# A change to a kernel

A Trainium2 kernel in raw Bass. Each change is traced through the code before it is run; then its result is given, and at the end why.

## The inputs

From the reference program:

~~~python
kernel_name = 'mk_adaln_attn_ffn_d1_seqx_r8_363b51'
~~~

The reference program's inputs, by name, type and shape:

~~~text
x: float32 [128, 32, 256]
itok_B_1_198: int32 [128]
itok_B_0_6: int32 [128]
L0_cond_weights: float32 [200, 32, 32]
L0_attn_W_qkv: float32 [8192, 256]
L0_attn_W_z: float32 [4096, 256]
L0_attn_W_b: float32 [32, 256]
L0_attn_W_a: float32 [32, 256]
L0_attn_conv_w: float32 [8192, 1, 4]
L0_attn_dt_bias: float32 [32]
L0_attn_A_log: float32 [32]
L0_attn_norm_w: float32 [128]
L0_attn_W_out: float32 [256, 4096]
L0_cond2_W: float32 [256, 256]
L0_cond2_A: float32 [8, 16, 256]
L0_cond2_Bm: float32 [8, 256, 16]
L0_cond2_scalings: float32 [8]
L0_ffn_W1: float32 [1024, 256]
L0_ffn_W2: float32 [256, 1024]
L0_ffn_W3: float32 [1024, 256]
~~~

## The kernel

This version passes the check below. Parts that the changes do not touch are left out, as marked.

~~~python
from contextlib import ExitStack
import numpy as np
import concourse.bass as bass
from concourse import mybir
F32 = mybir.dt.float32
F32R = mybir.dt.float32r
I32 = mybir.dt.int32
U32 = mybir.dt.uint32
ALU = mybir.AluOpType
ACT = mybir.ActivationFunctionType
P = 128
B, T, HID = 128, 32, 256
NTOK = B * T
QB = P // T
NQUAD = NTOK // P
CH = 512
NCH = NTOK // CH
QC = CH // P
BC = CH // T
KH = HID // P
NKH, NVH, HD, TAPS = 16, 32, 128, 4
NV = NVH // NKH
# ... lines 23 to 28 left out
AHEAD = 4
EARLY = 2 * NCH + AHEAD
def build_program(nc, x, itok_set, itok_ad, cond_w, w_qk, w_vz, w_o, w_ab, gate_col, norm_w,
                  lora_w, lora_a, lora_b, scal_col, ad_col, w1, w3, w2, had, ident_in, out):
    with ExitStack() as ctx:
        def sb(name, shape, dt=F32):
            return ctx.enter_context(nc.sbuf_tensor(name, shape, dt))
        def sem(name):
# ... lines 37 to 40 left out
        gates_d = nc.dram_tensor("gates_d", [2 * NVH, NTOK], F32, kind="Internal").ap()
        cums_d = nc.dram_tensor("cums_d", [NVH, NTOK], F32, kind="Internal").ap()
        xhi = sb("xhi", [P, KH, NTOK], F32R)
        xlo = sb("xlo", [P, KH, NTOK], F32R)
        acc = sb("acc", [P, NQUAD, HID])
        mixbuf = sb("mixbuf", [P, 8192], F32R)
        solve = sb("solve", [P, T * RW + 2 * NV * T * T])
        mixf = mixbuf[:, :].bitcast(F32)
        mixT = mixf.rearrange("p (v q t) -> p v q t", v=NV, q=NQUAD)
# ... lines 50 to 53 left out
        mix = solve[:, X0:X0 + NV * T * T].rearrange("p (v s t) -> p v s t", v=NV, s=T)
        step_tmp = sb("step_tmp", [P, NV * T * T // 4])
        beta_k_scale = step_tmp[:, 0:NV * T].rearrange("p (v t) -> p v t", v=NV)
        inv_norm = sb("inv_norm", [P, 2, T])
        gk = sb("gk", [P, 2, NV, T])
        beta_out_scale = gk[:, 1]
        ident = sb("ident", [P, P])
        ones = sb("ones", [P, 1])
        half = sb("half", [P, T // 2])
        wqk_in = sb("wqk_in", [P, 4 * P + 8])
# ... lines 64 to 69 stand in the diff
        taps_v = sb("taps_v", [P, NV, TAPS])
        wo_in = sb("wo_in", [P, NV * HID])
        wo_hi = sb("wo_hi", [P, NV, HID], F32R)
        wo_lo = sb("wo_lo", [P, NV, HID], F32R)
        nw = sb("nw", [P, 1])
        conv = sb("conv", [P, 2, CH])
        qkT = sb("qkT", [P, 2, 2, CH])
        y_halves = sb("y_halves", [P, 2, 2, CH], F32R)
        y_hi, y_lo = ([y_halves[:, h, p, :] for p in range(2)] for h in range(2))
        sqq = sb("sqq", [P, CH])
        rows = sb("rows", [P, 2, QC, RW])
        up_0 = qkT[:, 0, 0, :]
        vtok = sb("vtok", [P, CH])
        gateT = sb("gateT", [P, CH])
        conv_half = sb("conv_half", [P, CH])
        ysq = sb("ysq", [P, CH])
        ms = sb("ms", [P, 2, QC])
        rstd = sb("rstd", [P, 2, QC])
        small = sb("small", [P, 8])
        gate_cols = sb("gate_cols", [P, 2])
        idx = sb("idx", [P, 2], I32)
# ... lines 91 to 94 left out
        psRv = psR[:, 0:QC * RW].rearrange("p (q c) -> p q c", c=RW)
        ps_sums = psR[:, QC * RW:QC * RW + QC]
# ... lines 97 to 101 left out
        ld_idx, ld_gath, st_gath, ld_cw, ld_const = map(sem, (
            "ld_idx", "ld_gath", "st_gath", "ld_cw", "ld_const"))
        ld_xs = [sem(f"ld_x_chunk{g}") for g in range(NCH)]
        st_prods = [sem("st_prods_even"), sem("st_prods_odd")]
        zero_cw, cond_mm, cond_hi, cond_lo, gate_mm, gate_ev, wab_split = map(sem, (
            "zero_cw", "cond_mm", "cond_hi", "cond_lo", "gate_mm", "gate_ev", "wab_split"))
        betas_act, st_betas, dve_steps = map(sem, ("betas_act", "st_betas", "dve_steps"))
        g_act, g_abs, g_soft, g_cums, st_cums, consts_set, zero_mix, mask_set = map(sem, (
            "g_act", "g_abs", "g_soft", "g_cums", "st_cums", "consts_set", "zero_mix", "mask_set"))
        ld_wqk, ld_wvz, ld_wo, wqk_high, wvz_high, wqk_ready, wvz_ready = map(sem, (
            "ld_wqk", "ld_wvz", "ld_wo", "wqk_high", "wvz_high", "wqk_ready", "wvz_ready"))
        q_mm, k_mm, q_tap, k_tap, q_conv, k_conv, q_ready, k_ready, qk_chain = map(sem, (
            "q_mm", "k_mm", "q_tap", "k_tap", "q_conv", "k_conv", "q_ready", "k_ready", "qk_chain"))
        q_sq, prod_mm, rows_ev, ld_prods = map(sem, ("q_sq", "prod_mm", "rows_ev", "ld_prods"))
        ld_cums, ld_betas, diff_ready, diff_chain, dec_ready, solve_chain, mix_ready, st_mix, ld_mix = map(sem, (
            "ld_cums", "ld_betas", "diff_ready", "diff_chain", "dec_ready", "solve_chain", "mix_ready", "st_mix", "ld_mix"))
        v_mm, z_mm, v_tap, v_chain, v_conv, v_tr, v_tok, z_ready = map(sem, (
            "v_mm", "z_mm", "v_tap", "v_chain", "v_conv", "v_tr", "v_tok", "z_ready"))
# ... lines 120 to 126 stand in the diff
        x1_copy, x1_tr, x1_high, x1_low, xa_mm, xa_f, xa_high, xa_low, h_mm, h_high, h_low = map(sem, (
            "x1_copy", "x1_tr", "x1_high", "x1_low", "xa_mm", "xa_f", "xa_high", "xa_low", "h_mm", "h_high", "h_low"))
        up_mm, lin_mm, up_act, hid_f, hid_high, hid_low, ff_mm, ff_add, st_out = map(sem, (
            "up_mm", "lin_mm", "up_act", "hid_f", "hid_high", "hid_low", "ff_mm", "ff_add", "st_out"))
        cw_blk = solve[:, 0:NQUAD * P].rearrange("p (q d) -> p q d", d=P)
        gath = solve[:, 4096:4096 + T * T]
        cw = solve[:, 5120:5120 + NQUAD * T].rearrange("p (q d) -> p q d", d=T)
        GG = NCH // 2
        graw = solve[:, E0:E0 + GG * CH]
        gtmp = solve[:, X0:X0 + GG * CH]
        first_of = mixf[:, 0:GG * CH]
        AB = 2 * NVH
        wab_in = wvz_in[:, 0:KH * 3 * AB].rearrange("p (k n) -> p k n", k=KH)
# ... lines 140 to 145 stand in the diff
        w2_in = solve[:, 4096:6144].rearrange("p (j o) -> p j o", j=FT)
        lw_in = wqk_in[:, 0:KH * HID].rearrange("p (k o) -> p k o", k=KH)
        la_in = step_tmp[:, 0:HID].rearrange("p (k o) -> p k o", k=KH)
        lb_in = step_tmp[:, HID:2 * HID]
        hads = wo_in[:, 0:P]
        halves = [xh[:, :, :].rearrange("p k n -> p (k n)") for xh in (xhi, xlo)]
        w1h, w2h, w3h, lah, lbh, x1h, xah = ([h[:, a:b] for h in halves] for a, b in (
            (0, 2048), (2048, 4096), (4096, 6144), (6144, 6400), (6400, 6656), (6656, 7680), (7680, 8192)))
        lwh = [w[:, :, :].rearrange("p a b -> p (a b)") for w in (wqk_hi, wqk_lo)]
# ... lines 155 to 160 left out
        x1c = wvz_in[:, 0:QC * HID].rearrange("p (q h) -> p q h", q=QC)
# ... lines 162 to 169 left out
        waits_stood = sem("waits_stood")
        STEPS = T - 1
        EXP_SLOT = 1
        N_POW = 4
        BEFORE_CAUSE = -1000.0
        FIRST_SPLIT = 18
        BEFORE_STEPS = 1 + N_POW + 2 + 2 + 2 + 2 + 2
        N_PARTS = BEFORE_STEPS + 2 * STEPS + 1
        split_below = {0: FIRST_SPLIT}
        def periods():
            for i in range(NKH):
                n_qk = NCH if i < NKH - 3 else NCH - AHEAD if i == NKH - 3 else 0
# ... lines 182 to 192 left out
        def leave(eng, v0, heads, r):
# ... lines 194 to 197 left out
            rows_ = mix[:, vs, 0:r, r:T]
            return (lambda: eng.tensor_tensor(tmp, dec[:, vs, 0:r, r].unsqueeze(3).broadcast_to([P, heads, r, n]),
                                              mix[:, vs, r, r:T].unsqueeze(2).broadcast_to([P, heads, r, n]), ALU.mult),
                    lambda: eng.tensor_tensor(rows_, rows_, tmp, ALU.subtract))
        TH = T // 2
        prods_kq = prods[:, :, 0:2 * T].rearrange("p s (a t) -> p s a t", a=2)
        def region(h):
            return slice(h * TH, (h + 1) * TH), slice(h * TH, T), T - h * TH
        def start_at_one(eng, *sems):
            for s in sems:
                eng.sem_inc(s, 1)
        def alone(eng):
            eng.sem_inc(waits_stood, 1)
        block = ctx.enter_context(nc.Block())
        @block.sync
        def _(sp):
            xq = x.rearrange("(g q b) c h -> g (b c) q h", q=QC, b=QB)
            def load_x(g):
# ... lines 216 to 228 stand in the diff
            sp.dma_start(wvz_in[:, 0:KH * 3 * AB], w_ab).then_inc(ld_const, 16)
            sp.wait_ge(wqk_ready, 2)
            sp.dma_start(wqk_in[:, :], w_qk[1]).then_inc(ld_wqk, 16)
            sp.wait_ge(wab_split, 1)
            sp.dma_start(wvz_in[:, :], w_vz[0]).then_inc(ld_wvz, 16)
            sp.dma_start(wo_in[:, :], w_o[0]).then_inc(ld_wo, 16)
            beta_v = gates_d[NVH:2 * NVH].rearrange("(k v) (b t) -> k b v t", v=NV, t=T)
            cums_v = cums_d.rearrange("(k v) (b t) -> k b v t", v=NV, t=T)
            def by_head(rows):
                return rows.rearrange("h (n m c) -> m h n c", m=2, c=CH)
            def store_gates(dst, src, row0, done):
                for m in range(2):
                    r0 = m * AB + row0
                    sp.dma_start(by_head(dst)[m], src[r0:r0 + NVH, :].rearrange("h (n c) -> h n c", c=CH)).then_inc(done, 16)
# ... lines 243 to 246 left out
            def products(w0):
                for p in range(2):
                    sp.wait_ge(st_prods[p], (w0 + NCH) * 8 + 16)
            def load_prods(kk):
                sp.dma_start(solve[:, 0:T * RW],
                             prods_d[kk].rearrange("b t w -> b (t w)")).then_inc(ld_prods, 16)
            def store_mix(kk):
                sp.wait_ge(mix_ready, kk + 1)
                sp.dma_start(mix_d[kk].rearrange("b v s t -> b (v s t)"),
# ... lines 256 to 277 stand in the diff
                sp.wait_ge(wo_ready, NV * kk)
                sp.dma_start(wvz_in[:, :], w_vz[kk]).then_inc(ld_wvz, 16)
# ... lines 280 to 289 stand in the diff
            load_betas(0)
            load_qk(2)
            sp.wait_ge(diff_ready, 1)
            load_decays(1)
            load_qk(3)
            store_mix(0)
            sp.wait_ge(zero_mix, 1)
            load_mix_parts(0)
            products(NCH)
# ... lines 299 to 313 left out
            sp.wait_ge(wqk_ready, 2 * NKH)
            sp.wait_ge(wvz_ready, 4 * NKH)
            sp.wait_ge(wo_ready, NV * NKH)
            for dst, src in ((w1_in, w1), (w3_in, w3), (w2_in, w2), (lw_in, lora_w), (la_in, lora_a),
                             (lb_in, lora_b), (hads, had), (adi, itok_ad.partition_broadcast(P)),
                             (small[:, 2:3], scal_col), (small[:, 3:4], ad_col)):
                sp.dma_start(dst, src).then_inc(ld_ffn, 16)
            outq = out.rearrange("(c q b) t h -> c (b t) q h", q=QC, b=QB)
# ... lines 322 to 326 left out
        def _(pool):
# ... lines 328 to 330 left out
            pool.memset(cw_blk, 0.0).then_inc(zero_cw, 1)
            pool.memset(ones[:, :], 1.0)
            pool.memset(half[:, :], -0.5)
            pool.memset(rows[:, :, :, :], 0.0).then_inc(consts_set, 1)
            pool.memset(mixf[:, GG * CH:], 0.0)
            pool.memset(first_of, 1.0).then_inc(mask_set, 1)
            pool.wait_ge(mask_set, 1)
            pool.memset(first_of.rearrange("p (b t) -> p b t", t=T)[:, :, 0:1], 0.0).then_inc(mask_set, 1)
# ... lines 339 to 343 left out
            def qk_rest(n):
                pool.wait_ge(wqk_high, 2 * n + 2)
                pool.tensor_tensor(wqk_lo[:, :, :], wqk_in[:, 0:4 * P].rearrange("p (a b) -> p a b", a=4),
                                   wqk_hi[:, :, :].bitcast(F32), ALU.subtract).then_inc(wqk_ready, 2)
# ... lines 348 to 351 left out
            def qk_rest_half(n, a):
                ks = slice(KH * a, KH * a + KH)
                pool.wait_ge(wqk_high, 2 * n + (a + 1))
                pool.tensor_tensor(wqk_lo[:, ks, :], wqk_in[:, KH * P * a:KH * P * (a + 1)].rearrange("p (a b) -> p a b", a=KH),
                                   wqk_hi[:, ks, :].bitcast(F32), ALU.subtract).then_inc(wqk_ready, 1)
# ... lines 357 to 363 left out
            split(wab_hi, wab_lo, wab_in, wab_split, 1)
            qk_rest(1)
            def solve_parts(kk, base):
# ... lines 367 to 385 left out
                def scale_q(h):
# ... lines 387 to 389 left out
                    link(pool.tensor_tensor(p, p, inv_norm[:, 1, c].unsqueeze(1).broadcast_to([P, TH, w]), ALU.mult))
# ... lines 391 to 397 left out
                def decay_q(h):
# ... lines 399 to 403 left out
                    link(pool.tensor_tensor(mix[:, :, r, c], dec[:, :, r, c],
                                            prods_kq[:, r, 1, c].unsqueeze(1).broadcast_to([P, NV, TH, w]), ALU.mult))
                def decay_k(h):
                    after()
                    r, c, w = region(h)
                    link(pool.tensor_tensor(dec[:, :, r, c], dec[:, :, r, c],
                                            prods_kq[:, r, 0, c].unsqueeze(1).broadcast_to([P, NV, TH, w]), ALU.mult))
                def beta_k(h):
                    after()
                    r, c, w = region(h)
                    link(pool.tensor_tensor(dec[:, :, r, c], dec[:, :, r, c],
                                            beta_k_scale[:, :, c].unsqueeze(2).broadcast_to([P, NV, TH, w]), ALU.mult))
# ... lines 416 to 421 left out
                def beta_out(h):
# ... lines 423 to 426 left out
                    ins = pool.tensor_tensor(mix[:, :, r, c], mix[:, :, r, c],
                                             beta_out_scale[:, :, r].unsqueeze(3).broadcast_to([P, NV, TH, w]), ALU.mult)
# ... lines 429 to 444 left out
            def subtract_decays(kk):
# ... lines 446 to 449 left out
                for h in range(2):
                    r, c, w = region(h)
                    last = pool.tensor_tensor(dec[:, :, r, c], g[:, :, c].unsqueeze(2).broadcast_to([P, NV, TH, w]),
                                              g[:, :, r].unsqueeze(3).broadcast_to([P, NV, TH, w]), ALU.subtract)
                last.then_inc(diff_chain, 1)
            def mask_decays(kk):
                pool.wait_ge(diff_chain, kk + 1)
                alone(pool)
                for h in range(2):
                    for v in range(NV):
                        b = dec[:, v, h * TH:(h + 1) * TH, h * TH:(h + 1) * TH]
                        last = pool.affine_select(out=b, in_=b, compare_op=ALU.is_ge, fill=BEFORE_CAUSE, base=0,
                                                  pattern=[[-1, TH], [1, TH]], channel_multiplier=0)
                last.then_inc(diff_ready, 1)
            def differences(kk):
                subtract_decays(kk)
                mask_decays(kk)
            def rstd_of(u, par):
                pool.wait_ge(ms_ready, u + 1)
                pool.tensor_tensor(rstd[:, par, :], ms[:, par, :], half[:, 0:QC], ALU.pow).then_inc(rstd_ready, 1)
            first_parts = solve_parts(0, 1)
# ... lines 471 to 483 stand in the diff
            def period(i, n_qk, n_before):
                first, last = isinstance(i, int) and i == 0, isinstance(i, int) and i == NKH - 1
                parts, splits_ = [], []
                if not last:
                    parts = solve_parts(i + 1, i * N_PARTS + (1 + N_PARTS))
                    if not (isinstance(i, int) and i == NKH - 2):
                        parts += [(lambda: subtract_decays(i + 2), 3000), (lambda: mask_decays(i + 2), 1900)]
                else:
# ... lines 492 to 540 left out
            def x1_chunk(c):
                pool.tensor_copy(x1c, acc[:, bass.ds(c * QC, QC), :]).then_inc(x1_copy, 1)
# ... lines 543 to 555 left out
        def _(pe):
# ... lines 557 to 565 left out
            for g in range(NCH):
# ... lines 567 to 570 left out
                for k in range(KH):
                    for q in range(QC):
                        mm = pe.matmul(cond_banks[g % 3][k][:, q * P:(q + 1) * P], acc[:, g * QC + q, k * P:(k + 1) * P],
                                       cw_blk[:, g * QC + q, :], start=True, stop=True)
                mm.then_inc(cond_mm, 1)
            def gates_of(g):
                n, m = g // 2, g % 2
                ps = gate_banks[n % 2]
                if m == 0 and n >= 2:
                    pe.wait_ge(gate_ev, n - 1)
                win = slice(AB - AB * m, 3 * AB - AB * m)
                i = 0
                for k in range(KH):
                    for w, x_ in ((wab_hi, xhi), (wab_lo, xhi), (wab_hi, xlo)):
                        mm = pe.matmul(ps, w[:, k, win], x_[:, k, g * CH:(g + 1) * CH],
                                       start=(m == 0 and i == 0), stop=(m == 1 and i == 3 * KH - 1))
                        i += 1
                if m == 1:
                    mm.then_inc(gate_mm, 1)
            def qk_proj(w, par, c, first):
                for a, bank_, conv_done, mm_done in ((0, qk_banks[par][0], q_conv, q_mm),
                                                     (1, qk_banks[par][1], k_conv, k_mm)):
                    if not first:
                        pe.wait_ge(conv_done, w - 1)
                    three(bank_[:, :], wqk_hi, wqk_lo, KH * a, bass.ds(c, CH)).then_inc(mm_done, 1)
            def prods_of(w, par):
# ... lines 597 to 599 left out
                for q in range(QC):
                    for b in range(QB):
# ... lines 602 to 605 left out
                for q in range(QC):
                    for b in range(QB):
                        t0 = q * P + b * T
                        mm = pe.matmul(psRv[b * T:(b + 1) * T, q, 2 * T:2 * T + 1], sqq[:, t0:t0 + T], ones[:, 0:1],
                                       start=True, stop=True)
                mm.then_inc(prod_mm, 1)
            def stage1(w0, n_ch, first):
                for w in range(w0, w0 + 2):
                    if first:
                        pe.wait_ge(cond_hi, NCH - 1 + w)
# ... lines 616 to 623 stand in the diff
                        gates_of(g)
                    prods_of(w, w % 2)
            def v_proj(u, v, c):
                pe.wait_ge(v_conv, u + 1)
                three(psA[:, :], wvz_hi, wvz_lo, 4 * v, bass.ds(c, CH)).then_inc(v_mm, 1)
            def z_proj(u, v, c):
                pe.wait_ge(z_ready, u + 1)
                three(psB[:, :], wvz_hi, wvz_lo, 4 * v + 2, bass.ds(c, CH)).then_inc(z_mm, 1)
            def qk_half(w, a, c):
# ... lines 633 to 636 left out
                three(psQ[:, :], wqk_hi, wqk_lo, KH * a, bass.ds(c, CH)).then_inc((q_mm, k_mm)[a], 1)
            def turn_v(u, v):
                pe.wait_ge(v_conv, u + 1 + 1)
                pe.wait_ge(v_tok, u + 1)
                for q in range(QC):
                    mm = pe.transpose(psT[:, q * P:(q + 1) * P], conv[:, v, q * P:(q + 1) * P], ident[:, :])
                mm.then_inc(v_tr, 1)
            def sums_of(u):
                pe.wait_ge(y_sq, u + 1)
                pe.wait_ge(ms_ready, u)
                for q in range(QC):
                    for b in range(QB):
                        t0 = q * P + b * T
                        mm = pe.matmul(ps_sums[b * T:(b + 1) * T, q:q + 1], ysq[:, t0:t0 + T], ones[:, 0:1],
                                       start=True, stop=True)
                mm.then_inc(sum_mm, 1)
            def apply_mix(u, v, c):
                pe.wait_ge(v_tok, u + 1 + 1)
                pe.wait_ge(y_low, u + 1)
                for q in range(QC):
                    m0 = v * (NQUAD * P) + c + q * P
# ... lines 658 to 660 left out
            def out_proj(u, v, par):
                pe.wait_ge(acc_done, u + 1)
                pe.wait_ge(y_low, u + 2)
                for q in range(QC):
# ... lines 665 to 668 left out
            def period(i, n_qk, n_before):
                first, last = isinstance(i, int) and i == 0, isinstance(i, int) and i == NKH - 1
                def slot(j):
                    s, c, v = i * NU + j, j // 2, j % 2
                    if j < NU - 1:
                        if j == 0:
                            pe.wait_ge(wvz_ready, i * 4 + 3)
                        v_proj(s + 1, 1 - v, (j + 1) // 2 * CH)
# ... lines 677 to 679 left out
                    if c < n_qk:
                        if c == NCH - AHEAD:
                            pe.wait_ge(wqk_ready, i * 2 + (7 + v))
                        qk_half(i * NCH + (EARLY + c), v, (c + AHEAD) % NCH * CH)
                    turn_v(s, v)
                    if j < NV:
                        pe.wait_ge(wvz_ready, i * 4 + (2, 4)[j])
                    z_proj(s, v, c * CH)
                    done = half_of(i, j, n_qk, n_before)
                    if done and done[1] == 1:
                        pe.wait_ge(ms_ready, s - 1 if not first or j else 0)
                        prods_of(done[0], 0)
                    before = half_of(i, j - 1, n_qk, n_before) if j else None
                    if before and before[1] == 1:
                        pe.wait_ge(rows_ev, before[0] + 2)
# ... lines 695 to 701 stand in the diff
                    if not (first and j == 0):
                        if j in (1, 2):
                            pe.wait_ge(wo_ready, i * NV + j)
                        out_proj(s - 1, 1 - v, 1 - v)
# ... lines 706 to 725 stand in the diff
            pe.wait_ge(ld_ffn, 16 * 10)
            for j in range(FT):
                if j >= 2:
                    pe.wait_ge(had_ev, j - 1)
                pe.matmul((psA, psB)[j % 2][:, 0:HID], hads, w2_in[:, j, :], start=True, stop=True).then_inc(had_mm, 1)
            def three_of(ps, w, m, first=True, last=True):
                n, end = 0, 3 * len(w) - 1
                for a, b in zip(w, m):
                    for x_, y_ in ((0, 0), (1, 0), (0, 1)):
# ... lines 735 to 737 left out
            def turn_x1(c, first):
                pe.wait_ge(x1_copy, c + 1)
                for k, ps in ((0, psT), (1, psO)):
                    if not first:
                        pe.wait_ge(xa_f, c) if k == 0 else pe.wait_ge(x1_low, c * KH)
                    for q in range(QC):
# ... lines 744 to 771 left out
            def down(c, quads):
# ... lines 773 to 779 left out
                if quads[-1] == QC - 1:
# ... lines 781 to 792 left out
            down(NCH - 1, (0, 1))
            down(NCH - 1, (2, 3))
        @block.scalar
        def _(act):
            start_at_one(act, z_ready, v_tok, rows_ev)
            for s in st_prods:
                act.sem_inc(s, 16)
            def qk_high(n):
                act.wait_ge(ld_wqk, (n + 1) * 16)
# ... lines 802 to 807 stand in the diff
                    taps_set, 1)
            def qk_high_half(n, a):
                act.wait_ge(ld_wqk, (n + 1) * 16)
                act.wait_ge((q_mm, k_mm)[a], n * NCH)
                act.activation(wqk_hi[:, KH * a:KH * a + KH, :],
# ... lines 813 to 818 stand in the diff
            last.then_inc(zero_cw, 1)
            for g in range(NCH):
                act.wait_ge(cond_mm, g + 1)
                for k in range(KH):
                    last = act.activation(xhi[:, k, g * CH:(g + 1) * CH], cond_banks[g % 3][k], ACT.Copy)
                last.then_inc(cond_hi, 1)
                if g == 1:
                    qk_high(0)
            def gate_out(n):
                if n == 0:
                    act.wait_ge(ld_const, 16 * 4)
                act.wait_ge(gate_mm, n + 1)
                act.activation(graw[:, n * CH:(n + 1) * CH], gate_banks[n % 2], ACT.Identity,
                               bias=gate_cols[:, 0:1]).then_inc(gate_ev, 1)
            def soft_gates():
                act.activation(small[:, 4:5], gate_cols[:, 1:2], ACT.Exp).then_inc(g_act, 1)
                act.wait_ge(g_abs, GG)
                act.activation(gtmp, gtmp, ACT.Exp).then_inc(g_act, 1)
                act.wait_ge(g_act, 2)
                act.activation(gtmp, gtmp, ACT.Ln, bias=1.0).then_inc(g_act, 1)
            def betas():
                act.wait_ge(g_soft, 1)
                act.activation(graw, graw, ACT.Sigmoid).then_inc(betas_act, 1)
            def tap_qk(w, par, first=False):
                for a, mm, tap, rd in ((0, q_mm, q_tap, q_ready), (1, k_mm, k_tap, k_ready)):
                    act.wait_ge(mm, w + 1)
# ... lines 845 to 851 stand in the diff
                for a, cv, rd in ((0, q_conv, q_ready), (1, k_conv, k_ready)):
                    act.wait_ge(cv, w + 1)
                    act.activation(qkT[:, par, 1 - a, :], qk_conv[par][a], ACT.Silu).then_inc(rd, 1)
            def square_q(w, par):
                act.wait_ge(q_ready, w + 1)
                act.activation(sqq[:, :], qkT[:, par, 1, :], ACT.Square).then_inc(q_sq, 1)
            rows_d = prods_d.rearrange("k (c q b) t w -> (k c) (b t) q w", q=QC, b=QB)
            def rows_out(w, par, first):
                act.wait_ge(prod_mm, w + 1)
                if not first:
                    act.wait_ge(st_prods[par], (w - par) * 8 + 16)
                act.activation(rows[:, par, :, 0:2 * T + 1], psRv[:, :, 0:2 * T + 1], ACT.Copy).then_inc(rows_ev, 1)
                act.wait_ge(rows_ev, w + 2)
                act.dma_start(rows_d[w], rows[:, par]).then_inc(st_prods[par], 16)
            def stage1(w0, n_ch, first, behind={}):
                tap_qk(w0, 0, first)
                tap_qk(w0 + 1, 1, first)
                for w in range(w0, w0 + n_ch):
                    silu_qk(w, w % 2, first and w < w0 + 2)
                    if w > w0:
                        rows_out(w - 1, (w - 1) % 2, False)
                    square_q(w, w % 2)
                    if w + 2 < w0 + n_ch:
                        tap_qk(w + 2, w % 2)
                    if w - w0 in behind:
                        behind[w - w0]()
                rows_out(w0 + (n_ch - 1), 1, False)
            def tap_v(u, v):
                act.wait_ge(v_mm, u + 1)
                if not (isinstance(u, int) and u < 2):
                    act.wait_ge(v_tr, u)
                act.activation(conv[:, v, :], psA[:, :], ACT.Copy, scale=taps_v[:, v, TAPS - 1:TAPS]).then_inc(v_tap, 1)
            def tap_half(w, a):
                act.wait_ge((q_mm, k_mm)[a], w + 1)
# ... lines 886 to 889 left out
                act.activation(conv_half[:, :], psQ[:, :], ACT.Copy,
                               scale=taps_qk[:, a, TAPS - 1:TAPS]).then_inc((q_tap, k_tap)[a], 1)
# ... lines 892 to 903 left out
            def y_parts(u, par):
                act.wait_ge(y_ready, u + 1 + 1)
                act.wait_ge(out_mm, u)
                act.activation(y_hi[par], yT, ACT.Copy).then_inc(y_high, 1)
                act.wait_ge(sum_mm, u)
                act.activation(ysq[:, :], yT, ACT.Square).then_inc(y_sq, 1)
            def mean_square(u, par):
                act.wait_ge(sum_mm, u + 1)
                act.activation(ms[:, par, :], ps_sums, ACT.Copy, scale=1.0 / HD, bias=1e-6).then_inc(ms_ready, 1)
            def vz_high(n):
                act.wait_ge(ld_wvz, (n + 1) * 16)
                act.wait_ge(ld_wo, (n + 1) * 16)
                act.activation(taps_v[:, :, :], wvz_in[:, 8 * P:8 * P + 8].rearrange("p (a b) -> p a b", a=2), ACT.Copy)
                act.activation(wo_hi[:, :, :], wo_in[:, :].rearrange("p (v o) -> p v o", v=NV), ACT.Copy, scale=nw[:, 0:1])
                act.activation(wvz_hi[:, :, :], wvz_in[:, 0:8 * P].rearrange("p (a b) -> p a b", a=8),
                               ACT.Copy).then_inc(wvz_high, 4)
            def vz_high_quarter(n, a):
# ... lines 921 to 924 left out
                else:
                    act.wait_ge(v_mm, n * NU - 1 + v)
                    act.wait_ge(v_conv, n * NU + v)
                    act.activation(taps_v[:, v, :], wvz_in[:, 8 * P + TAPS * v:8 * P + TAPS * (v + 1)], ACT.Copy)
                act.activation(wvz_hi[:, KH * a:KH * a + KH, :],
                               wvz_in[:, KH * P * a:KH * P * (a + 1)].rearrange("p (a b) -> p a b", a=KH),
                               ACT.Copy).then_inc(wvz_high, 1)
            def wo_high(n, v):
                act.wait_ge(ld_wo, (n + 1) * 16)
                act.wait_ge(out_mm, n * NU + v)
                act.activation(wo_hi[:, v, :], wo_in[:, v * HID:(v + 1) * HID], ACT.Copy,
                               scale=nw[:, 0:1]).then_inc(wo_split, 1)
            def decay_exp(kk):
                act.wait_ge(diff_ready, kk + 1)
                for h in range(2):
                    r, c, _ = region(h)
                    last = act.activation(dec[:, :, r, c], dec[:, :, r, c], ACT.Exp)
                last.then_inc(dec_ready, 1)
            def period(i, n_qk, n_before):
                first, last = isinstance(i, int) and i == 0, isinstance(i, int) and i == NKH - 1
                def slot(j):
# ... lines 946 to 953 left out
                    if not (last and j == NU - 1):
                        tap_v(s + 1, 1 - v)
# ... lines 956 to 969 left out
                    if not last:
                        for a in {13: (0,), 14: (1, 2), 15: (3,)}.get(j, ()):
                            vz_high_quarter(i + 1, a)
                    if j == EXP_SLOT and not last:
                        decay_exp(i + 1)
                        act.activation(small[0:1, 7:8], small[0:1, 4:5], ACT.Silu)
                    if j == 0 and not first:
                        wo_high(i, 0)
# ... lines 978 to 993 stand in the diff
            for j in range(FT):
                act.wait_ge(had_mm, j + 1)
                if j == 0:
                    act.wait_ge(w_low, 2 * KH)
                act.activation(w2b[:, j, :], (psA, psB)[j % 2][:, 0:HID], ACT.Copy).then_inc(had_ev, 1)
            def x1_highs(c, first):
                for k, ps in ((0, psT), (1, psO)):
                    act.wait_ge(x1_tr, c * KH + (k + 1))
                    if not first:
                        act.wait_ge(h_mm, c)
                    act.activation(x1h[0][:, k, :], ps[:, :], ACT.Copy).then_inc(x1_high, 1)
            def xa_highs(c):
                act.wait_ge(xa_f, c + 1)
                act.activation(xah[0], xa_m, ACT.Copy).then_inc(xa_high, 1)
            def h_highs(c, first):
                for o, ps in ((0, psA), (1, psB)):
# ... lines 1010 to 1012 left out
                    act.activation(hTh[0][:, o, :], ps[:, :], ACT.Copy).then_inc(h_high, 1)
            def up_highs(c, first):
                for m in range(FT + 1):
# ... lines 1016 to 1020 left out
                    if m:
# ... lines 1022 to 1024 left out
                        act.activation(hidh[0][:, m - 1, :], hidf[:, (m - 1) % 2, :], ACT.Copy).then_inc(hid_high, 1)
# ... lines 1026 to 1039 left out
        def _(dve):
# ... lines 1041 to 1043 left out
            for b in range(2):
                last = dve.tensor_copy(cw_blk[32 * b:32 * b + 32, :, 32 * b:32 * b + 32], cw[32 * b:32 * b + 32, :, :])
            last.then_inc(zero_cw, 1)
            for g in range(NCH):
                dve.wait_ge(cond_hi, g + 1)
                for k in range(KH):
                    cols = slice(g * CH, (g + 1) * CH)
# ... lines 1051 to 1053 left out
            def gate_abs(n):
                cols = slice(n * CH, (n + 1) * CH)
                dve.wait_ge(gate_ev, n + 1)
                dve.scalar_tensor_tensor(gtmp[:, cols], graw[:, cols], -1.0, graw[:, cols], ALU.mult,
                                         ALU.min).then_inc(g_abs, 1)
            def gate_sums():
                dve.wait_ge(g_act, 3)
                dve.scalar_tensor_tensor(gtmp, graw, 0.0, gtmp, ALU.max, ALU.add).then_inc(g_soft, 1)
                dve.wait_ge(g_soft, 1)
                dve.wait_ge(mask_set, 2)
# ... lines 1064 to 1069 stand in the diff
                return dve.scalar_tensor_tensor(d, s, w[:, TAPS - 1 - j:TAPS - j], d, ALU.mult, ALU.add)
            def conv_qk(w, par):
                banks, bufs = qk_banks[par], qk_conv[par]
                for n in range(3):
                    for a in range(2):
                        if n == 0:
# ... lines 1076 to 1082 stand in the diff
                for j in (1, 2, 3):
                    if j > 1:
                        dve.wait_ge(v_chain, u * 2 + j)
                    ins = tap(conv[:, v, :], psA, taps_v[:, v, :], j)
                    ins.then_inc(v_chain if j < 3 else v_conv, 1)
            def gate_y(u):
                dve.wait_ge(o_mm, u + 1 + 1)
                dve.wait_ge(z_ready, u + 1 + 1)
                dve.wait_ge(y_low, u + 1)
                dve.tensor_tensor(yT, psO[:, :], gateT[:, :], ALU.mult).then_inc(y_ready, 1)
            def add_out(u, par, quad):
                dve.wait_ge(rstd_ready, u + 1)
                dve.wait_ge(out_mm, u + 1 + 1)
                for q in range(QC):
# ... lines 1097 to 1105 left out
            def wo_rest_half(n, v):
                dve.wait_ge(wo_split, n * NV - NV + v + 1)
                dve.scalar_tensor_tensor(wo_lo[:, v, :], wo_in[:, v * HID:(v + 1) * HID], nw[:, 0:1],
                                         wo_hi[:, v, :].bitcast(F32), ALU.mult, ALU.subtract).then_inc(wo_ready, 1)
            def conv_half_of(w, a):
                dve.wait_ge((q_tap, k_tap)[a], w + 1)
                for n in range(3):
                    if n:
                        dve.wait_ge(qk_chain, w * 4 + (2 * a + n))
                    tap(conv_half[:, :], psQ, taps_qk[:, a, :], n + 1).then_inc(
                        qk_chain if n < 2 else (q_conv, k_conv)[a], 1)
            def help_solve(kk):
                dve.wait_ge(solve_chain, 1 + kk * N_PARTS + BEFORE_STEPS + 2 * (T - split_below[kk]))
# ... lines 1119 to 1125 left out
            def stage1(w0, n_ch):
                for w in range(w0, w0 + n_ch):
                    conv_qk(w, w % 2)
            def period(i, n_qk, n_before):
                first, last = isinstance(i, int) and i == 0, isinstance(i, int) and i == NKH - 1
                def slot(j):
                    s, c, v = i * NU + j, j // 2, j % 2
                    if not (first and j < 2):
                        add_out(s - 2, v, (j - 2) % NU // 2 * QC)
# ... lines 1135 to 1138 left out
                    if j in (1, 2) and not first:
                        wo_rest_half(i, j - 1)
                    if c < n_qk:
                        conv_half_of(i * NCH + (EARLY + c), v)
                    gate_y(s)
                for j in range(NU):
                    slot(j)
            dve.wait_ge(wqk_ready, 2)
            stage1(0, NCH)
# ... lines 1148 to 1157 stand in the diff
            help_solve(0)
            run_periods(dve, period)
            y_rest(NKH * NU - 1, 1)
            add_out(NKH * NU - 2, 0, (NCH - 1) * QC)
            add_out(NKH * NU - 1, 1, (NCH - 1) * QC)
            dve.wait_ge(ld_ffn, 16 * 10)
            dve.wait_ge(z_mm, NKH * NU)
            dve.tensor_copy(adf, adi).then_inc(msk, 1)
            dve.wait_ge(msk, 1)
            dve.tensor_scalar(maskb, adf, small[:, 3:4], small[:, 2:3], ALU.is_equal, ALU.mult).then_inc(msk, 1)
# ... lines 1168 to 1195 left out
            def add_x1(c, quad, first):
# ... lines 1197 to 1199 left out
                dve.tensor_tensor(outs, psWv[:, :, :], acc[:, bass.ds(quad, QC), :], ALU.add).then_inc(ff_add, 1)
# ... lines 1201 to 1228 left out
            with dve.Fori(1, NCH - 1) as c:
# ... lines 1230 to 1233 left out
                add_x1(c, c * QC, False)
            hidden(NCH - 1, False)
            add_x1(NCH - 1, (NCH - 1) * QC, False)
def kernel(x, itok_B_1_198, itok_B_0_6, L0_cond_weights, L0_attn_W_qkv, L0_attn_W_z, L0_attn_W_b, L0_attn_W_a,
# ... lines 1238 to 1246 left out
    taps = np.asarray(L0_attn_conv_w).reshape(-1, HD, TAPS)
# ... lines 1248 to 1252 left out
    tv = taps[2 * kdim:].reshape(NKH, NV, HD, TAPS)
    vz = np.concatenate([wv[:, 0], wzz[:, 0], wv[:, 1], wzz[:, 1], tv[:, 0], tv[:, 1]], axis=2)
    wo = np.asarray(L0_attn_W_out).T.reshape(NKH, NV, HD, HID).transpose(0, 2, 1, 3).reshape(NKH, HD, NV * HID)
    ab = np.concatenate([np.asarray(L0_attn_W_a), np.asarray(L0_attn_W_b)]).T.reshape(KH, P, 2 * NVH).transpose(1, 0, 2)
    wab = np.zeros((P, KH, 6 * NVH), np.float32)
    wab[:, :, 2 * NVH:4 * NVH] = ab
    gcol = np.zeros((2, 2, NVH, 2), np.float32)
# ... lines 1260 to 1262 left out
    had = np.ones((1, 1), np.float32)
# ... lines 1264 to 1291 left out
~~~

## The check

Each version is built for the chip and then run in the instruction-level simulator with its race detector on. The run must end, and the outputs must be finite and agree with the reference within bounds. A version can fail by a data race, a semaphore race, a deadlock, NaN or inf, wrong values, a read of memory that it has not written, or a refusal by the build. The simulator fills memory that was never written with NaN and refuses most reads of bytes that still belong to an earlier tile.

## Change 1, to the kernel above

~~~diff
--- before.py
+++ after.py
@@ -64,6 +64,7 @@
         wqk_hi = sb("wqk_hi", [P, 4, P], F32R)
         wqk_lo = sb("wqk_lo", [P, 4, P], F32R)
         taps_qk = sb("taps_qk", [P, 2, TAPS])
+        taps_next = sb("taps_next", [P, 2, TAPS])
         wvz_in = sb("wvz_in", [P, 8 * P + 8])
         wvz_hi = sb("wvz_hi", [P, 8, P], F32R)
         wvz_lo = sb("wvz_lo", [P, 8, P], F32R)
@@ -120,7 +121,8 @@
         y_high, y_low, wo_ready = map(sem, ("y_high", "y_low", "wo_ready"))
         o_mm, y_ready, y_sq, out_mm, ms_ready, rstd_ready, acc_done = map(sem, (
             "o_mm", "y_ready", "y_sq", "out_mm", "ms_ready", "rstd_ready", "acc_done"))
-        sum_mm, ld_mix_end, wo_split, taps_set = map(sem, ("sum_mm", "ld_mix_end", "wo_split", "taps_set"))
+        sum_mm, ld_mix_second, ld_mix_end, wo_split, taps_set = map(sem, (
+            "sum_mm", "ld_mix_second", "ld_mix_end", "wo_split", "taps_set"))
         ld_ffn, had_mm, had_ev, had_add, w2_ready, w_high, w_low, lora_high, lora_low, msk = map(sem, (
             "ld_ffn", "had_mm", "had_ev", "had_add", "w2_ready", "w_high", "w_low", "lora_high",
             "lora_low", "msk"))
@@ -140,6 +142,8 @@
         wab_hi, wab_lo = (w[:, :, :].rearrange("p a b -> p (a b)")[:, 0:KH * 3 * AB].rearrange("p (k n) -> p k n", k=KH)
                           for w in (wvz_hi, wvz_lo))
         cond_banks = ((psA[:, :], psB[:, :]), (psT[:, :], psO[:, :]), (psW[:, 0:CH], psW[:, CH:2 * CH]))
+        AT_ONCE = NCH + AHEAD
+        taps_early = lambda w: taps_next if w >= 2 * NCH else taps_qk
         gate_banks = (psS[:, :], psW[:, 0:CH])
         w1_in = solve[:, 0:2048].rearrange("p (k n) -> p k n", k=KH)
         w3_in = solve[:, 2048:4096].rearrange("p (k n) -> p k n", k=KH)
@@ -216,13 +220,12 @@
                 sp.dma_start(acc[:, g * QC:(g + 1) * QC, :], xq[g]).then_inc(ld_xs[g], 16)
             sp.dma_start(idx[:, 0:1], itok_set).then_inc(ld_idx, 16)
             load_x(0)
-            load_x(1)
             sp.wait_ge(ld_gath, 16)
             sp.dma_start(gathered_d, gath).then_inc(st_gath, 16)
             sp.dma_start(wqk_in[:, :], w_qk[0]).then_inc(ld_wqk, 16)
             sp.wait_ge(st_gath, 16)
             sp.dma_start(cw, gathered_d.rearrange("(q b) (c d) -> (b c) q d", b=QB, d=T)).then_inc(ld_cw, 16)
-            for g in range(2, NCH):
+            for g in range(1, NCH):
                 load_x(g)
             for dst, src in ((ident[:, :], ident_in), (nw[:, :], norm_w), (gate_cols[:, :], gate_col)):
                 sp.dma_start(dst, src).then_inc(ld_const, 16)
@@ -256,22 +259,22 @@
                              solve[:, X0:X0 + NV * T * T]).then_inc(st_mix, 16)
             def load_mix(kk, q0, q1, loaded):
                 src = mix_d[kk].rearrange("(q b) v s t -> b v s q t", b=QB)
-                for b in range(QB):
-                    for v in range(NV):
+                for v in range(NV):
+                    for b in range(QB):
                         sp.dma_start(mixT[32 * b:32 * b + 32, v, q0:q1, 32 * b:32 * b + 32],
-                                     src[b, v, :, q0:q1]).then_inc(loaded, 16)
+                                     src[b, v, :, q0:q1]).then_inc(loaded[v], 16)
             def load_mix_parts(kk):
                 sp.wait_ge(st_mix, (kk + 1) * 16)
                 if kk:
                     sp.wait_ge(o_mm, kk * NU + 1 - NV)
-                load_mix(kk, 0, NQUAD - QC, ld_mix)
+                load_mix(kk, 0, NQUAD - QC, (ld_mix, ld_mix_second))
                 if kk:
                     sp.wait_ge(o_mm, kk * NU + 1)
-                load_mix(kk, NQUAD - QC, NQUAD, ld_mix_end)
+                load_mix(kk, NQUAD - QC, NQUAD, (ld_mix_end, ld_mix_end))
             def load_qk(n):
                 sp.wait_ge(wqk_ready, 2 * n)
-                if n > 3:
-                    sp.wait_ge(taps_set, 2 * (n - 3))
+                if n > 1:
+                    sp.wait_ge(taps_set, 2 * (n - 1))
                 sp.dma_start(wqk_in[:, :], w_qk[n]).then_inc(ld_wqk, 16)
             def load_vz(kk):
                 sp.wait_ge(wvz_ready, 4 * kk)
@@ -280,10 +283,10 @@
                 sp.dma_start(wo_in[:, :], w_o[kk]).then_inc(ld_wo, 16)
             products(0)
             load_prods(0)
+            sp.wait_ge(betas_act, 1)
+            store_gates(gates_d[NVH:2 * NVH], graw, NVH, st_betas)
             sp.wait_ge(g_cums, 2)
             store_gates(cums_d, gtmp, 0, st_cums)
-            sp.wait_ge(betas_act, 1)
-            store_gates(gates_d[NVH:2 * NVH], graw, NVH, st_betas)
             sp.wait_ge(st_cums, 32)
             load_decays(0)
             sp.wait_ge(st_betas, 32)
@@ -471,13 +474,11 @@
             for n, (piece, _) in enumerate(first_parts):
                 if n == 1 + N_POW + 2:
                     vz_rest(0)
-                    pool.wait_ge(g_cums, 2)
-                    pool.memset(first_of, 0.0).then_inc(zero_mix, 1)
                     pool.wait_ge(st_cums, 32)
-                    pool.memset(mix[:, :, :, :], 0.0)
+                    pool.memset(mix[:, :, TH:T, 0:TH], 0.0)
                     pool.wait_ge(st_betas, 32)
                     differences(0)
-                if n == BEFORE_STEPS + 6:
+                if n == BEFORE_STEPS:
                     qk_rest(2)
                 piece()
             differences(1)
@@ -616,8 +617,12 @@
                         pe.wait_ge(cond_lo, NCH - 1 + w)
                     qk_proj(w, w % 2, (w - w0) * CH, first)
                 for w in range(w0, w0 + n_ch - 2):
-                    qk_proj(w + 2, w % 2, (w + 2 - w0) * CH, False)
+                    if w + 2 == 2 * NCH:
+                        pe.wait_ge(wqk_ready, 6)
+                    qk_proj(w + 2, w % 2, (w + 2) % NCH * CH, False)
                     prods_of(w, w % 2)
+                    if first and 1 <= w <= NCH // 2:
+                        gates_of(w - 1)
             def stage1_end(w0, n_ch, between=()):
                 for w in (w0 + n_ch - 2, w0 + n_ch - 1):
                     for g in between[w - (w0 + n_ch - 2)] if between else ():
@@ -695,7 +700,9 @@
                     if not (first and j == 0):
                         sums_of(s - 1)
                     if j == 0:
-                        pe.wait_ge(ld_mix, (i + 1) * (16 * QB * NV))
+                        pe.wait_ge(ld_mix, (i + 1) * (16 * QB))
+                    if j == 1:
+                        pe.wait_ge(ld_mix_second, (i + 1) * (16 * QB))
                     if j == NU - NV:
                         pe.wait_ge(ld_mix_end, (i + 1) * (16 * QB * NV))
                     apply_mix(s, v, c * CH)
@@ -706,20 +713,17 @@
                 for j in range(NU):
                     slot(j)
             pe.wait_ge(wqk_ready, 2)
+            pe.wait_ge(wab_split, 1)
             stage1(0, NCH, True)
-            pe.wait_ge(wab_split, 1)
-            stage1_end(0, NCH, ((0,), (1, 2)))
-            for g in range(3, NCH):
+            stage1_end(0, NCH, ((4,), (5,)))
+            for g in range(6, NCH):
                 gates_of(g)
             pe.wait_ge(wqk_ready, 4)
-            stage1(NCH, NCH, False)
-            stage1_end(NCH, NCH)
-            pe.wait_ge(wqk_ready, 6)
-            stage1(2 * NCH, AHEAD, False)
+            stage1(NCH, AT_ONCE, False)
             pe.wait_ge(wvz_ready, 4)
             pe.wait_ge(q_conv, EARLY - 1)
             v_proj(0, 0, 0)
-            stage1_end(2 * NCH, AHEAD)
+            stage1_end(NCH, AT_ONCE)
             run_periods(pe, period)
             sums_of(NKH * NU - 1)
             out_proj(NKH * NU - 1, 1, 1)
@@ -802,6 +806,13 @@
                 act.activation(taps_qk[:, :, :], wqk_in[:, 4 * P:4 * P + 8].rearrange("p (a b) -> p a b", a=2), ACT.Copy)
                 act.activation(wqk_hi[:, :, :], wqk_in[:, 0:4 * P].rearrange("p (a b) -> p a b", a=4),
                                ACT.Copy).then_inc(wqk_high, 2)
+            def qk_weights_high(n):
+                act.wait_ge(ld_wqk, (n + 1) * 16)
+                act.wait_ge(k_mm, n * NCH)
+                act.activation(wqk_hi[:, :, :], wqk_in[:, 0:4 * P].rearrange("p (a b) -> p a b", a=4),
+                               ACT.Copy).then_inc(wqk_high, 2)
+            def copy_taps(dst):
+                return act.activation(dst[:, :, :], wqk_in[:, 4 * P:4 * P + 8].rearrange("p (a b) -> p a b", a=2), ACT.Copy)
             def taps_of_half(n, a):
                 act.wait_ge((q_conv, k_conv)[a], n * NCH)
                 act.activation(taps_qk[:, a, :], wqk_in[:, 4 * P + TAPS * a:4 * P + TAPS * (a + 1)], ACT.Copy).then_inc(
@@ -813,6 +824,7 @@
                                wqk_in[:, KH * P * a:KH * P * (a + 1)].rearrange("p (a b) -> p a b", a=KH),
                                ACT.Copy).then_inc(wqk_high, 1)
             act.wait_ge(zero_cw, 1)
+            act.activation(small[:, 5:6], cw_blk[:, 0, 0:1], ACT.Copy)
             act.wait_ge(ld_cw, 16)
             for b in range(2, QB):
                 last = act.activation(cw_blk[32 * b:32 * b + 32, :, 32 * b:32 * b + 32], cw[32 * b:32 * b + 32, :, :], ACT.Copy)
@@ -845,7 +857,7 @@
                     if not first:
                         act.wait_ge(rd, w - 1)
                     act.activation(qk_conv[par][a], qk_banks[par][a][:, :], ACT.Copy,
-                                   scale=taps_qk[:, a, TAPS - 1:TAPS]).then_inc(tap, 1)
+                                   scale=taps_early(w)[:, a, TAPS - 1:TAPS]).then_inc(tap, 1)
             def silu_qk(w, par, first):
                 if not first:
                     act.wait_ge(prod_mm, w - 1)
@@ -978,16 +990,18 @@
                 for j in range(NU):
                     slot(j)
             act.wait_ge(consts_set, 1)
-            stage1(0, NCH, True)
-            qk_high(1)
-            for n in range(GG):
+            stage1(0, NCH, True, {3: lambda: gate_out(0), 5: lambda: qk_weights_high(1), 6: lambda: gate_out(1)})
+            copy_taps(taps_qk).then_inc(taps_set, 2)
+            for n in range(2, GG):
                 gate_out(n)
             soft_gates()
             vz_high(0)
             betas()
-            stage1(NCH, NCH, False, {2: lambda: decay_exp(0)})
-            qk_high(2)
-            stage1(2 * NCH, AHEAD, False, {AHEAD - 2: lambda: tap_v(0, 0)})
+            def next_weights():
+                qk_weights_high(2)
+                copy_taps(taps_next)
+            stage1(NCH, AT_ONCE, False, {1: lambda: decay_exp(0), NCH - 3: next_weights, AT_ONCE - 2: lambda: tap_v(0, 0)})
+            copy_taps(taps_qk).then_inc(taps_set, 2)
             run_periods(act, period)
             y_parts(NKH * NU - 1, 1)
             mean_square(NKH * NU - 1, 1)
@@ -1064,6 +1078,7 @@
                 dve.tensor_tensor_scan(gtmp, first_of, gtmp, 0.0, ALU.mult, ALU.add).then_inc(g_cums, 1)
                 dve.wait_ge(g_cums, 1)
                 dve.tensor_scalar(gtmp, gtmp, small[:, 4:5], -1.0, ALU.mult, ALU.mult).then_inc(g_cums, 1)
+                dve.memset(first_of, 0.0).then_inc(zero_mix, 1)
             def tap(dst, ps, w, j):
                 d = dst.rearrange("p (b t) -> p b t", t=T)[:, :, j:T]
                 s = ps[:, :].rearrange("p (b t) -> p b t", t=T)[:, :, 0:T - j]
@@ -1076,7 +1091,7 @@
                             dve.wait_ge((q_tap, k_tap)[a], w + 1)
                         else:
                             dve.wait_ge(qk_chain, w * 4 + (2 * n - 1 + a))
-                        tap(bufs[a], banks[a], taps_qk[:, a, :], n + 1).then_inc(
+                        tap(bufs[a], banks[a], taps_early(w)[:, a, :], n + 1).then_inc(
                             qk_chain if n < 2 else (q_conv, k_conv)[a], 1)
             def conv_v(u, v):
                 dve.wait_ge(v_tap, u + 1)
@@ -1148,10 +1163,7 @@
             for n in range(GG):
                 gate_abs(n)
             gate_sums()
-            dve.wait_ge(wqk_ready, 4)
-            stage1(NCH, NCH)
-            dve.wait_ge(wqk_ready, 6)
-            stage1(2 * NCH, AHEAD)
+            stage1(NCH, AT_ONCE)
             dve.wait_ge(wvz_ready, 4)
             wo_rest()
             conv_v(0, 0)
~~~

### Trace

Step 1. The hunks in order.
- `taps_next` adds 32 bytes per partition.
- Semaphore `ld_mix_second` is added.
- `AT_ONCE` = 12; `taps_early(w)` picks `taps_next` for w >= 16.
- SP: `load_x(1)` moves later.
- SP: `load_mix` loops v outermost, with one semaphore per v. `load_qk` waits on `taps_set` from n = 2. The beta store moves ahead of the cums store.
- Pool: the `first_of` zeroing and the `g_cums` wait go, the `mix` memset shrinks, and `qk_rest(2)` moves to n == BEFORE_STEPS.
- PE: gates 0..3 interleave in stage 1, stages 2 and 3 merge, and the `ld_mix` waits split.
- ACT: `qk_weights_high` and `copy_taps` are added, plus a one-column read of `cw_blk` into `small[:, 5:6]`; gates and weight splits go behind stage pieces.
- DVE: it zeroes `first_of`, uses `taps_early`, and loses two `wqk_ready` waits.

Step 2. Are the mix loads counted right? QB = 4, so v = 0 gives 4 DMAs x 16 = 64 on `ld_mix`, and v = 1 gives 64 on `ld_mix_second`. Slot 0 (v = 0) waits (i+1)*64 on the first, and slot 1 (v = 1) waits (i+1)*64 on the second. `ld_mix_end` takes 128, matching `16 * QB * NV`. The next period's loads wait on `o_mm`, which follows these waits. The counts hold for i = 0, a middle i and 15.

Step 3. Does `taps_set` count? The copy after the first stage gives 2 and `load_qk(2)` waits 2. The copy after the merged stage gives 4 and `load_qk(3)` waits 4. Weights n = 3 add two halves, giving 6, and `load_qk(4)` waits 6. Can SP stall for ever at `load_qk(3)`? Before the second copy ACT needs, among others, PE and DVE results, its own row DMAs, `ld_wqk` 48, `diff_ready` 1 and `v_mm`. SP has already issued `load_decays(0)`, `load_betas(0)`, `load_qk(2)` and the wvz load, and `load_decays(1)` also precedes. No cycle.

Step 4. PE gates. w = 1..4 issue gates 0..3; `stage1_end` issues 4 before `prods_of(6)` and 5 before `prods_of(7)`; then come 6 and 7. Gate 4 waits `gate_ev` 1, raised by `gate_out(0)` behind w = 3, which needs `gate_mm` 1 from PE's w = 2. Gate 6 waits `gate_ev` 2, raised behind w = 6 after `gate_mm` 2 from w = 4. Is psW still a conditioning bank? Projection w = 1 waited for `cond_hi` and `cond_lo` 8, so it is evacuated. The `qk_banks` line is left out, but the old order already ran gates beside convolutions of both parities, so the banks differ. Each gate group stays alone in its bank, so a foreign `start=True` clears none of its bits. `graw` may overlay `cw_blk`, but `gate_mm` follows every conditioning matmul.

Step 5. Weight replacement. `qk_weights_high(1)` runs behind w = 5, after `tap_qk(7)` waited for `k_mm` 8; its own wait is also 8, so every old projection is done. For n = 2 it is behind w = 13, after `tap_qk(15)`, with `k_mm` 16. PE takes `wqk_ready` 6 before projection 16. The columns `(w + 2) % NCH` run 2..7, 0..3 as they should. Pool reaches `qk_rest(2)` at n = 15, after the first solve step; the earlier pieces need `decay_exp(0)`, behind w = 9. No deadlock.

Step 6. Taps. `taps_qk` is overwritten after `silu_qk(7)` waited for both convolutions at 8, and later at 20. DVE's reads of the new taps wait for `q_tap`/`k_tap` from later ACT instructions. ACT's own reads: after the first copy there is a wait on `g_act` 2, and after `taps_next` `square_q(14)` waits for ACT's own `q_ready`. After the last copy the deciding slot lines are partly left out.

Step 7. Zeroing of `first_of` and `mix`. DVE's memset follows `dve.wait_ge(g_cums, 1)`, so the scan that reads the mask is done. `mask_set` 2 follows Pool's memset of the rest, and SP waits for `zero_mix`. Shrunk memset: regions 0 (rows 0:16, columns 0:32) and 1 (16:32, 16:32) are written whole by `decay_q`; the remaining rows 16:32, columns 0:16 are zeroed. `st_cums` 32 implies `g_cums` 2. Covered.

Step 8. Stores. `betas_act` needs `g_soft` and `vz_high(0)`, whose loads SP issued earlier. `rows_out` ends with w = 19, parity 1, as its literal 1 says. These are consistent. The SBUF growth is 32 bytes; the total cannot be formed from the printed lines.

Step 9. The added ACT read: `act.activation(small[:, 5:6], cw_blk[:, 0, 0:1], ACT.Copy)`. Its data is Pool's zeros, after `zero_cw` 1, so it is initialised. It reads all 128 partitions at q = 0, d = 0. Who writes there next? ACT writes partitions 64..127 at columns 64 and up, so there is no overlap. DVE, for b = 0, writes `cw_blk[0:32, :, 0:32]`, which contains partitions 0..31, q = 0, column 0. These are the same bytes.

Step 10. What orders ACT's read before DVE's write? The read carries no increment. ACT's next increment there is `last.then_inc(zero_cw, 1)`, the partner of DVE's own; PE consumes them. `ld_cw` comes from SP's chain through `ld_gath` and `st_gath`, which takes nothing from ACT. DVE's preceding waits are left out, but they would need ACT's `zero_cw` increment to close this, and the old kernel had no reason for that. The Trainium skill's architecture overview says engines run in parallel and synchronize only through semaphores. The gather chain is probably longer in time than the small read, but that is timing, not an order. The value read is never used, so the numbers would survive; the access pair is still unordered.

Step 11. Weighing. Counts, banks and waits elsewhere close. The one open fault is the read of `cw_blk` column 0 on ACT against DVE's write of partitions 0..31. It is met first, before conditioning. The forecast is a data race, with doubt because the DVE's opening waits are unseen and the write normally comes much later than the read.

Verdict before the run: it fails with a data race (chance of passing: 46 in 100).

### Result

The version failed with a data race.

~~~text
RaceCondition: Single-core race (core 0)
WRITE(solve) without proper synchronization with prior op READ(solve) which is Activation instruction #1, but this WRITE is only synchronized with Activation instructions through #0.
Prior Instruction I-26669 : ACT Activation wait:S[zero_cw]>=1 out=[dt.float32@small_set+5:[[8, 128], [1, 1]]] in=[dt.float32@solve_set:[[6176, 128], [1, 1]], 0, 1, 0] func=ActivationFunctionType.Copy 
Current Instruction I-33991 : DVE TensorCopy wait:S[ld_cw]>=16 out=[dt.float32@solve_set:[[6176, 32], [128, 32], [1, 32]]] in=[dt.float32@solve_set+5120:[[6176, 32], [1, 1024]]] 
~~~

## Trying a fix

Steps 9 and 10 found this fault: I-26669 is the `small[:, 5:6]` read and I-33991 the DVE `cw` copy, whose printed wait is for `ld_cw`. The repair can avoid its bytes; at partitions 64..127, column 0 stays zero.

~~~diff
--- before.py
+++ after.py
@@ -825,5 +825,5 @@
                                ACT.Copy).then_inc(wqk_high, 1)
             act.wait_ge(zero_cw, 1)
-            act.activation(small[:, 5:6], cw_blk[:, 0, 0:1], ACT.Copy)
+            act.activation(small[64:128, 5:6], cw_blk[64:128, 0, 0:1], ACT.Copy)
             act.wait_ge(ld_cw, 16)
             for b in range(2, QB):
~~~

DVE fills partitions 0..63 and ACT fills columns 64 and up, so the early read shares no byte with either fill, and Pool's zeros precede it. Later reuse of `solve` follows ACT's `zero_cw` increment. No count or space changes. The open risk is a hidden fault, above all ACT's own use of `taps_qk` after the last `copy_taps`, whose slot lines are partly left out. Chance of passing: 77 in 100.

The patched version failed with a data race.

~~~text
RaceCondition: Single-core race (core 0)
READ(taps_qk) without proper synchronization with prior op WRITE(taps_qk) which is Activation instruction #180, but this READ is only synchronized with Activation instructions through #178.
Prior Instruction I-27089 : ACT Activation out=[dt.float32@taps_qk_set:[[8, 128], [1, 8]]] in=[dt.float32@wqk_in_set+512:[[520, 128], [1, 8]], 0, 1, 0] func=ActivationFunctionType.Copy  update:S[taps_set]+=2
Current Instruction I-27094 : ACT Activation wait:S[k_ready]>=20 out=[dt.float32@conv_half_set:[[512, 128], [1, 512]]] in=[dt.float32@psS_set:[[512, 128], [1, 512]], 0, dt.float32@taps_qk_set+3:[[8, 128], [1, 1]], 0] func=ActivationFunctionType.Copy  update:S[q_tap]++1
~~~

### A second try, on top of the first

The first fault is gone: the message no longer names `solve`, and a fault that it hid shows. I-27089, ACT's #180, is the last `copy_taps(taps_qk)`, writing eight columns and adding 2 to `taps_set`. I-27094 reads column 3 of `taps_qk` as its scale and raises `q_tap`: the first `tap_half`, w = 20, a = 0. It waits for `k_ready` 20, but that and its other waits order it only through ACT's #178. `k_ready` 20 comes from `silu_qk(19)`, ahead of the copy, and only SP's `load_qk` is printed waiting on `taps_set`. The change set this off by copying the taps after the merged stage instead of before the third. A repair must make ACT wait for its own copy. The earlier copies have the intervening waits that step 6 found; this one needs `taps_set` 2 + 2 = 4.

~~~diff
--- before.py
+++ after.py
@@ -1003,4 +1003,5 @@
             stage1(NCH, AT_ONCE, False, {1: lambda: decay_exp(0), NCH - 3: next_weights, AT_ONCE - 2: lambda: tap_v(0, 0)})
             copy_taps(taps_qk).then_inc(taps_set, 2)
+            act.wait_ge(taps_set, 4)
             run_periods(act, period)
             y_parts(NKH * NU - 1, 1)
~~~

Both copies precede the wait on ACT, so the count of 4 is reached without another engine and cannot deadlock. Every later ACT read of `taps_qk` follows the completed copy. The later half-copies raise `taps_set` only after this wait, so its count stays unambiguous, and SP's thresholds are unchanged. What remains is a fault further on in the periods, in slot lines that are partly left out but that the change does not touch. Chance of passing: 85 in 100.

The patched version passed the check.

The run confirms that both reported races are gone and that 4 is reached without a deadlock; the patched version was not run on a chip. The first run tested the narrowed read alone, and the second added the `taps_set` wait. The patch cures both faults and keeps the change. ACT's early read now spans partitions 64..127, and ACT's queue stops until its own tap copy completes. The wait could also stand before the first `tap_half`.

## Why change 1 failed

The first rule is in the message: DVE's write must be ordered after ACT's read of the same bytes, and the skill's architecture overview says that engines are ordered only by semaphores. Before the change ACT read nothing of `cw_blk` there.

The second fault has the same-engine rule: a read after a write needs a wait that covers the write's completion, or an explicit drain between them. The Trainium skill's VectorE page measured on trn2 that, with no semaphore between, a ScalarE accumulator output used as the next instruction's `scale` is read stale. That is the case of two adjacent instructions; the lines between this copy and the first `tap_half` are partly left out, so the run shows a missing order and not a stale value on a chip. Before the change `qk_high(2)` copied the taps ahead of the split that raises `wqk_high`, and the next `tap_qk` waited for projections made with those weights. The moved copy raises only `taps_set`, on which ACT did not wait.

On a chip the pair on `cw_blk` is equally unordered, but the write does not depend on the read, and no printed line uses `small[:, 5:6]`. Only a dead value could change, so the results are likely unharmed. This is not run, and some lines are left out.

The trace in hindsight. Steps 9 and 10 decided the first result: they named the read, the DVE write of partitions 0..31 and the missing increment.

Step 10 rested on DVE's left-out opening waits; the message settles that doubt: it orders the write only after ACT's instructions through #0, and the read is #1. Its remark that PE consumes `zero_cw` also rested on left-out lines.

Step 6 left open whether ACT's later reads follow the last `copy_taps(taps_qk)`. The run of the first try settled it: they did not. That was a second fault, hidden by the first, and the patched version closes it. The intervening waits that step 6 gave for the two earlier copies hold.

To carry over. When an added instruction reads a buffer, even if its result is unused, check its source operand against every other engine's later writes to those bytes. Such a read holds back a write only if the writing engine waits, directly or through others, on an increment from the read or from a later instruction of the reading engine. When a copy is moved, check also that its own engine's next read still waits, directly or through others, for an increment from the copy or from a later compute instruction of that engine, or that an explicit drain stands between them.
